# A change to a kernel

A Trainium2 kernel in raw Bass. Each change is traced through the code before it is run; then its result is given, and at the end why.

## The inputs

From the reference program:

~~~python
kernel_name = 'mk_gnn_preln_d2_gnn_r8_2fd842'
~~~

The reference program's inputs, by name, type and shape:

~~~text
x: float32 [6250, 128]
src: int32 [200000]
dst: int32 [200000]
edge_attr_128: float32 [200000, 128]
edge_weight: float32 [200000]
L0_gnn_W: float32 [128, 128]
L0_gnn_a: float32 [1, 256]
L1_gnn_W1: float32 [3, 128, 128]
L1_gnn_b1: float32 [3, 128]
L1_gnn_g_mlp: float32 [3, 128]
L1_gnn_be_mlp: float32 [3, 128]
L1_gnn_W2: float32 [3, 128, 128]
L1_gnn_b2: float32 [3, 128]
L1_gnn_g_out: float32 [3, 128]
L1_gnn_be_out: float32 [3, 128]
~~~

## The kernel

This version passes the check below. Parts that the changes do not touch are left out, as marked.

~~~python
from contextlib import ExitStack
import concourse.bass as bass
from concourse import mybir
ALU = mybir.AluOpType
ACT = mybir.ActivationFunctionType
AX = mybir.AxisListType
# ... lines 7 to 12 stand in the diff
NODES = 6250
EDGES = 200000
LAYERS = 3
BLOCKS = -(-NODES // P)
LAST = NODES - (BLOCKS - 1) * P
COLS = BLOCKS * P
CHUNK = 512
CHUNKS = -(-COLS // CHUNK)
BY_CHUNK = CHUNK // P
TAIL_BLOCKS = 3
SETTLE = 9
PART_LEAD = 2
ELU_AT = 5
TAIL_FROM = BLOCKS - TAIL_BLOCKS
# ... lines 27 to 32 stand in the diff
BY_BANK = CHUNK // ROW
FILLS = -(-BLOCKS // BY_BANK)
# ... lines 35 to 60 left out
G_TILES = 7
G_CHUNKS = BLOCKS // G_TILES
G_HALVES = 2 * G_CHUNKS
BUCKETS = 36
BANK = (0, 1, 2, 3, 4, 0, 1, 5, 2, 3, 0, 1, 4, 5)
HOT = (0, 1, 2, 3, 0, 1, 2)
BANKS, HOTS = max(BANK) + 1, max(HOT) + 1
def since(places):
# ... lines 69 to 77 stand in the diff
WINDOW_AT = 2
LOAD_AT = 6
# ... lines 80 to 82 left out
BY_UNIT = G_CHUNKS
G_UNITS = G_HALVES // BY_UNIT
# ... lines 85 to 87 left out
UNITS = WHOLE_UNITS + 1
# ... lines 89 to 92 left out
U_WINDOW = 64
OTHERS = GROUPS - BUCKETS
FAR_LOADED = 16 * (6 + 1 + REST_U + 2 + T - 1 - TAIL_T)
STEP = 1
# ... lines 97 to 109 left out
def build(nc, x, src, dst, edge_attr, edge_weight, W, a, W1, b1, g_mlp, be_mlp, W2, b2, g_out, be_out, out):
    ctx = ExitStack()
    with ctx:
        def sb(name, shape, dt=F32):
            return ctx.enter_context(nc.sbuf_tensor(name, shape, dt))
        def sem(name):
            return ctx.enter_context(nc.semaphore(name))
        att_rows = nc.dram_tensor("att_rows", (ATT_ROWS, PARTS * ROW), BF16).ap()
# ... lines 118 to 121 left out
        gin_rows = [nc.dram_tensor(f"gin_rows{n}", (NODES, D), F32).ap() for n in range(LAYERS)]
# ... lines 123 to 129 left out
        nodes = sb("nodes", [P, BLOCKS, D])
# ... lines 131 to 140 left out
        ident = sb("ident", [P, P])
# ... lines 142 to 145 left out
        lane_one = sb("lane_one", [P, 1])
# ... lines 147 to 152 left out
        stat = sb("stat", [P, 7, BLOCKS])
        ln = sb("ln", [P, BLOCKS, 6])
        ln_mv = sb("ln_mv", [P, BLOCKS, 2])
# ... lines 156 to 176 left out
        def placed(name, shape, dt, at):
            size = (2 if dt == BF16 else 4)
            for n in shape[1:]:
                size *= n
            end = at + -(-size // 32) * 32
            assert OVER <= at and end <= TOP, (name, at, end)
            return nc.alloc_sbuf_tensor_at(name, shape, dt, offset=at), end
        SORTED_AT = TOP - 42528
        low, at = placed("low", [P, 2, BLOCKS * GROUPS], F32, SORTED_AT)
        abuf, at = placed("abuf", [P, 2, HALF_T, D], F32, at)
        ridx, at = placed("ridx", [P, GROUPS, T], I32, at)
        att, at = placed("att", [P, BLOCKS, ROW], F32, SORTED_AT)
        unit_dst, at = placed("unit_dst", [P, UNITS, U], F32, at)
        far_by_group, at = placed("far_by_group", [P, OTHERS, T], F32, at)
        assert at <= TOP - 6368
        row_part = ridx[:, :, :].bitcast(F32)
        fld, at = placed("fld", [P, FIELDS, GROUPS, T], BF16, OVER)
        iota_b, at = placed("iota_b", [P, BLOCKS, T], BF16, at)
        hi_bf, at = placed("hi_bf", [P, GROUPS, T], BF16, at)
# ... lines 196 to 198 left out
        src_i, at = placed("src_i", [P, GROUPS, T], I32, SORT_AT)
        dst_i, at = placed("dst_i", [P, GROUPS, T], I32, at)
        wgt, at = placed("wgt", [P, GROUPS, T], F32, at)
        part_i, LAST_AT = placed("part_i", [P, GROUPS, T], I32, at)
        last_part, at = placed("last_part", [P, BLOCKS, ROW], BF16, LAST_AT)
        assert at <= SORTED_AT, (at, SORTED_AT, nc.sbuf_base)
        blk_hot = []
        at = SORT_AT
# ... lines 207 to 209 left out
        scan, at = placed("scan", [P, BLOCKS, OH_T], BF16, at)
        keep_mask, at = placed("keep_mask", [P, BLOCKS, OH_T], BF16, at)
        first_hot, at = placed("pos_hot0", [P, T, P], BF16, at)
        assert at <= LAST_AT, (at, LAST_AT)
        second_hot, at = placed("pos_hot1", [P, T, P], BF16, WORK_AT)
        pos_hot = (first_hot, second_hot)
        second_field, at = placed("field1", [P, FIELDS * BLOCKS, T], BF16, at)
        field = (sums[:, COLUMNS:COLUMNS + FIELDS * BLOCKS * T // 2].bitcast(BF16).rearrange("p (f t) -> p f t", t=T), second_field)
        stage, at = placed("stage", [P, 2, P], F32, at)
# ... lines 219 to 223 left out
        turned_hot, at = placed("turned_hot", [P, 2, GROUPS * P], BF16, OVER)
        val, at = placed("val", [P, A_SLOTS, A_TILES, SUM], F32, at)
        src_hot, at = placed("src_hot", [P, A_SLOTS, A_TILES, P], F32, at)
        h_win, at = placed("h_win", [P, GROUPS, PARTS * ROW], BF16, at)
        z, at = placed("z", [P, 3, A_SLOTS, A_TILES], F32, at)
        lx, at = placed("lx", [P, STEP, ROW], F32, at)
        ly, at = placed("ly", [P, STEP, ROW], F32, at)
        lhot, at = placed("lhot", [P, STEP, P], F32, at)
        lidx, at = placed("lidx", [P, 4, STEP], I32, at)
        lsm, at = placed("lsm", [P, 5, STEP], F32, at)
        own, at = placed("own", [P, TAIL_BLOCKS, D], F32, at)
        elu, at = placed("elu", [P, TAIL_BLOCKS, D], F32, at)
        places, at = placed("places", [P, GROUPS + 1], F32, at)
        list_f, at = placed("list_f", [1, GROUPS + 1], F32, at)
# ... lines 238 to 252 stand in the diff
        attr = sums[:, 0:COLS].rearrange("p (b d) -> p b d", d=D)
        left_over = sums[:, 0:COLUMNS].rearrange("p (g t) -> p g t", t=T)
        two_parts = agg0[:, 0:BLOCKS * ROW].bitcast(BF16).rearrange("p (b t c) -> p b t c", t=2, c=ROW)
        low_lo, low_w = low[:, 0, :], low[:, 1, :]
        ps = ctx.enter_context(nc.psum_tensor("ps", [P, 8, CHUNK], F32))
# ... lines 258 to 263 left out
        s_var, s_std, s_scaled = sem("variance_ready"), sem("deviation_ready"), sem("scale_ready")
        s_normed = [sem(f"normed{n}") for n in range(2)]
        s_turned, s_copied = sem("turned"), sem("turned_copied")
        TURNS = {t: k * CHUNKS for k, t in enumerate(["att_in", "gin_in"] + [f"gin_out{n}" for n in range(LAYERS)])}
# ... lines 268 to 279 left out
        s_thot, s_given, s_zl, s_ez, s_e = sem("turned_hot_ready"), sem("rows_given"), sem("leaky_ready"), sem("exp_ready"), sem("e_ready")
        s_shot, s_val, s_added, s_kept = sem("src_hot_ready"), sem("val_ready"), sem("val_summed"), sem("block_kept")
# ... lines 282 to 290 stand in the diff
        s_ug, s_ua = [sem(f"unit_gathered{k}") for k in range(2)], [sem(f"unit_attr_loaded{k}") for k in range(2)]
        s_uraw, s_umsg, s_uhot, s_usum, s_uagg = sem("unit_raw_ready"), sem("unit_message_ready"), sem("unit_hot_ready"), sem("unit_used"), sem("unit_added")
        s_lg = [{t: sem(f"gleft_{t}{n}") for t in ("loaded", "gathered", "raw", "msg", "hot", "win", "added", "done")} for n in range(LAYERS)]
# ... lines 294 to 296 left out
        s_out = sem("own_rows_loaded_then_out_stored")
# ... lines 298 to 300 left out
            return t[0:FULL * GE].rearrange("(g p t) -> p g t", p=P, t=T)
        def rows_of(t, c):
# ... lines 303 to 308 stand in the diff
            return [(b, LAST if b == BLOCKS - 1 else P) for b in range(4 * c, min(4 * c + 4, BLOCKS))]
        def chunks_before(n, m):
            return (2 * n + m) * CHUNKS
        def kept_by_dve(m, c):
            return m == 1 and c % 3 != 1
        def wait_kept(eng, n, m, c):
# ... lines 315 to 317 left out
            eng.wait_ge(s_mmv if by_dve else s_mmk, count)
        PIECES = ((0, 13), (13, 25), (25, 37), (37, BLOCKS))
        LEFT_READY, LAST_READY = (1, 2, 4, 6), (3, 5, 7, 8)
        ALL_ROWS = 16 * (2 * len(PIECES) + 1)
        def left_of(n):
            begin, end = PIECES[n]
# ... lines 324 to 341 left out
        def normed(eng, c):
            if c % 2 == 0:
                eng.wait_ge(s_normed[1], c // 2 + 1)
            else:
                eng.wait_ge(s_normed[0], CHUNKS + c // 2 + 1)
# ... lines 347 to 355 left out
        def of_place(n, g, k, whole, rest):
            p = half_place(k)
            of_layer = whole * len(range(p, UNITS, 2)) + (rest - whole if (UNITS - 1) % 2 == p else 0)
            last = rest if isinstance(g, int) and unit(g, k) == UNITS - 1 else whole
# ... lines 360 to 366 left out
        def window_at(reg):
# ... lines 368 to 379 stand in the diff
            sp.dma_start(nodes[0:LAST, BLOCKS - 1, :], x[whole:NODES]).then_inc(s_nodes, 16)
# ... lines 381 to 419 left out
            rows = att_rows[0:COLS].rearrange("(b p) c -> p b c", p=P)
            sp.dma_start(att_rows[COLS:ATT_ROWS], zeros[:, 0:PARTS * ROW // 2].bitcast(BF16)).then_inc(s_att_row, 16)
            def store_first(n):
                begin, end = PIECES[n]
# ... lines 424 to 466 left out
            def load_left(columns, done, freed):
                most = listed(rounds_i, slice(0, 1), GROUPS + 1)
                with sp.Fori(0, most) as j:
                    g, steps = listed(group_i, bass.ds(j, 1), GROUPS), listed(steps_i, bass.ds(j, 1), STEPS)
                    with sp.Fori(0, steps) as s:
                        sp.wait_ge(freed, STEPS * j + s + 1)
                        with nc.allow_non_contiguous_dma(reason="one edge to a partition"):
                            for to, of in columns:
                                sp.dma_start(to, of[:, bass.ds(g * T + s * STEP, STEP)]).then_inc(done, 16)
            load_left(((lidx[:, 0, :], left_src), (lidx[:, 1, :], left_dst), (lsm[:, 0, :], left_w), (lsm[:, 1, :], left_u)),
# ... lines 477 to 490 stand in the diff
                             slots[at, :, c * G_TILES * D:(c + 1) * G_TILES * D].rearrange("o p e -> (o p) e")).then_inc(s_attr[c], 16)
            def load_unit(n, i, k):
                sp.wait_ge(s_usum, n * UNITS + unit(i, k) - 1 + 2)
                u = unit(i, k)
                if isinstance(i, int) and u == UNITS - 1:
# ... lines 496 to 498 left out
                else:
                    of = edge_attr[UNITS_AT:REST_AT].rearrange("(u p k) d -> u p (k d)", p=P, k=U)
                    of = of[slice(u, u + 1) if isinstance(u, int) else bass.ds(u, 1)]
                    sp.dma_start(unit_attr[:, half_place(k), :, :].rearrange("p k d -> p (k d)"), of.rearrange("o p e -> (o p) e")).then_inc(s_ua[half_place(k)], 16)
            def load_group(n, i):
                for h in range(G_HALVES):
                    if h % 2 == 0:
                        load_chunk(n, i, h // 2)
                    if h % BY_UNIT == LOAD_AT and unit_at(i, h) is not None:
# ... lines 508 to 516 stand in the diff
                load_group(n, BUCKETS - 1)
                load_left(((gidx[:, 0, :], left_src), (gidx[:, 1, :], left_dst), (gidx[:, 2, :], left_eid), (gsm[:, 0, :], left_v)),
# ... lines 519 to 528 stand in the diff
            pool.memset(ident[:, :], 1.0)
            pool.memset(tri[:, :], 1.0).then_inc(s_const, 1)
            pool.wait_ge(s_const, 1)
            pool.affine_select(out=ident[:, :], in_=ident[:, :], compare_op=ALU.is_equal, fill=0.0,
# ... lines 533 to 548 left out
            for k in range(3):
                first = P - 2 * BLOCKS if k == 0 else 0
# ... lines 551 to 571 left out
            def gather_left(gathers, ready, each, done):
                most = listed(rounds_i, slice(0, 1), GROUPS + 1)
                with pool.Fori(0, most) as j:
                    steps = listed(steps_i, bass.ds(j, 1), STEPS)
                    with pool.Fori(0, steps) as s:
                        pool.wait_ge(ready, 16 * each * (STEPS * j + s + 1))
                        pool.sem_inc(s_pool, 1)
                        for k in range(STEP):
                            for to, of, idx in gathers:
                                pool.indirect_dma_start(out=to[:, k, :], out_offset=None, in_=of,
                                                        in_offset=bass.IndirectOffsetOnAxis(ap=idx[:, k:k + 1], axis=0)).then_inc(done, 16)
# ... lines 583 to 586 left out
            gather_left(((lx, h_rows, lidx[:, 1, :]), (ly, h_rows, lidx[:, 0, :])), s_la["loaded"], 4, s_la["gathered"])
            pool.wait_ge(s_kept, LEFT_AT + 2)
# ... lines 589 to 600 stand in the diff
                            gather_left(((gx, gin_rows[n], gidx[:, 0, :]), (gy, edge_attr, gidx[:, 2, :])), s_lg[n]["loaded"], 4, s_lg[n]["gathered"])
                        u = unit(i, k)
                        pool.wait_ge(s_uraw, n * UNITS + u - 1 + 2)
                        for t in range(tiles_of(i, k)):
                            half = G_HALVES * i + BY_UNIT * k + t - GATHER_LEAD
                            pool.wait_ge(s_used, G_HALVES * (n * BUCKETS + 1) + half)
                            pool.indirect_dma_start(out=unit_x[:, half_place(k), t, :], out_offset=None, in_=gin_rows[n],
                                                    in_offset=bass.IndirectOffsetOnAxis(ap=unit_src[:, u, t:t + 1], axis=0)).then_inc(s_ug[half_place(k)], 16)
        @block.scalar
        def _(act):
            act.wait_ge(s_w_turned, 1)
            act.activation(W_turned[:, :], ps[:, 7, 0:D], ACT.Copy).then_inc(s_w_kept, 1)
            act.wait_ge(s_w_turned, 2)
            act.activation(W_sb[:, D:ROW], ps[:, 7, 0:2], ACT.Copy).then_inc(s_w_kept, 1)
            act.wait_ge(s_var, 1)
            act.activation(stat[:, 4, :], stat[:, 3, :], ACT.Sqrt).then_inc(s_std, 1)
            for c in range(CHUNKS):
                act.wait_ge(s_turned, TURNS["att_in"] + c + 1)
# ... lines 619 to 725 left out
            def settle(p, more):
                act.wait_ge(s_elu, p + 2)
                act.activation(elu[:, 0, :], sums[:, p * SUM:p * SUM + D] if isinstance(p, int) else sums[:, bass.ds(p * SUM, D)], ACT.Exp).then_inc(s_expm, 1)
# ... lines 729 to 737 left out
            for c in range(A_CHUNKS):
                weigh(BLOCKS - 1, c, False)
                if c == ELU_AT:
                    settle(BLOCKS - 1 - LEFT_AT, False)
                    act.dma_start(own[:, :, :], h_rows[TAIL_FROM * P:COLS, 0:D].rearrange("(b p) c -> p b c", p=P)).then_inc(s_out, 16)
            act.wait_ge(s_elu, TAIL_FROM + 2)
            act.activation(elu[:, :, :], sums_of(TAIL_FROM, BLOCKS)[:, :, 0:D], ACT.Exp).then_inc(s_expm, 1)
            act.wait_ge(s_var, 2)
            act.activation(stat[:, 4, :], stat[:, 3, :], ACT.Sqrt).then_inc(s_std, 1)
# ... lines 747 to 753 stand in the diff
                w = width(c)
# ... lines 755 to 781 stand in the diff
                    act.activation(attr[:, first:first + tiles, :], attr[:, first:first + tiles, :], ACT.Relu).then_inc(s_msg, 1)
                def message_of_unit(i, k):
                    tiles = tiles_of(i, k)
                    act.wait_ge(s_uraw, n * UNITS + unit(i, k) + 1 + 2)
                    act.activation(unit_attr[:, half_place(k), 0:tiles, :], unit_attr[:, half_place(k), 0:tiles, :], ACT.Relu).then_inc(s_umsg, 1)
                def left_message():
                    with act.Fori(0, listed(rounds_i, slice(0, 1), GROUPS + 1)) as j:
# ... lines 789 to 807 stand in the diff
                group_of(BUCKETS - 1)
                def keep(m, c):
                    to, w = (flat, agg)[m], width(c)
                    act.wait_ge(s_mm, chunks_before(n, m) + c + 1)
                    act.activation(to[:, c * CHUNK:c * CHUNK + w], ps[:, 4 + c % 4, 0:w], ACT.Identity,
                                   bias=par[:, 3 * m, n:n + 1]).then_inc(s_mmk, 1)
                def normalise(m, c):
                    to, w = (flat, agg)[m], width(c)
# ... lines 816 to 821 stand in the diff
                    act.wait_ge(s_bnv, 2 * n + m + 1)
                    act.activation(bn_t[:, 1:2], bn_t[:, 0:1], ACT.Sqrt).then_inc(s_bns, 1)
                    act.wait_ge(s_bnp, 2 * n + m + 1)
                    for c in range(CHUNKS):
# ... lines 826 to 835 stand in the diff
            def link(ins):
                steps[0] += 1
                ins.then_inc(s_step, 1)
                vec.wait_ge(s_step, steps[0])
            def moments(begin):
                for b in range(begin, BLOCKS):
                    ins = vec.bn_stats(ln[:, b, :], nodes[:, b, :])
# ... lines 843 to 846 left out
                vec.tensor_scalar(stat[:, 3, :], ln_mv[:, :, 1], LN_EPS, None, ALU.add).then_inc(s_var, 1)
            vec.memset(zeros[:, :], 0.0)
            vec.memset(nodes[96:P, BLOCKS - 1, :], 0.0).then_inc(s_pad, 1)
# ... lines 850 to 904 left out
            def leave(n):
                begin, end = PIECES[n]
# ... lines 907 to 910 left out
            def last_of(n):
                begin, end = PIECES[n]
# ... lines 913 to 1006 left out
            def settle(p, c):
# ... lines 1008 to 1010 left out
                rows, total = sums[:, at], sums[:, slice(p * SUM + D, p * SUM + SUM) if isinstance(p, int) else bass.ds(p * SUM + D, 1)]
                node = nodes[:, slice(p, p + 1) if isinstance(p, int) else bass.ds(p, 1), :].rearrange("p o d -> p (o d)")
                done = SETTLE * p
# ... lines 1014 to 1099 left out
            vec.sem_inc(s_la["done"], 1)
            vec.wait_ge(s_list, 1)
            with vec.Fori(0, listed(rounds_i, slice(0, 1), GROUPS + 1)) as j:
                windows = listed(windows_i, bass.ds(j, 1), BLOCKS)
                with vec.Fori(0, listed(steps_i, bass.ds(j, 1), STEPS)) as s:
# ... lines 1105 to 1115 left out
                    with vec.Fori(0, windows) as w:
# ... lines 1117 to 1120 left out
                        part = sums[:, bass.ds(w * SUM, SUM)]
                        vec.tensor_tensor(part, part, ps[:, 7, 0:SUM], ALU.add).then_inc(s_la["added"], 1)
                        vec.wait_ge(s_la["added"], BLOCKS * q + w + 1)
                    vec.sem_inc(s_la["done"], 1)
# ... lines 1125 to 1131 left out
            rows = sums_of(TAIL_FROM, BLOCKS)
# ... lines 1133 to 1138 left out
            vec.wait_ge(s_out, 16 * OWN_LOADS)
# ... lines 1140 to 1147 left out
            link(vec.tensor_tensor(nodes[:, of, :], nodes[:, of, :], elu[:, :, :], ALU.add))
# ... lines 1149 to 1151 left out
            link(vec.reciprocal(stat[:, 5, :], stat[:, 4, :]))
            vec.scalar_tensor_tensor(stat[:, 6, :], ln_mv[:, :, 0], -1.0, stat[:, 5, :], ALU.mult, ALU.mult).then_inc(s_scaled, 1)
            vec.memset(agg[:, NODES:AGG_COLS], 0.0)
# ... lines 1155 to 1164 stand in the diff
            vec.sem_inc(s_agg, 1)
            vec.sem_inc(s_uraw, 2)
            vec.sem_inc(s_uagg, 1)
            vec.sem_inc(s_used, G_HALVES)
# ... lines 1169 to 1187 stand in the diff
                    vec.wait_ge(s_used, halves_before + G_HALVES * g + 2 * c + 2 - 2 * HOT_SINCE[c] + G_HALVES)
                    vec.tensor_tensor(dst_hot[:, HOT[c], :, :], iota_one[:, :].unsqueeze(1).to_broadcast([P, G_TILES, P]),
                                      dl.rearrange("p o b -> p (o b)").unsqueeze(2).to_broadcast([P, G_TILES, P]), ALU.is_equal).then_inc(s_dhot, 1)
                def add_attributes(i, h):
                    first, tiles = half_of(h)
                    if h % 2 == 0:
                        vec.wait_ge(s_attr[h // 2], 16 * (n * BUCKETS + i + 1))
                    vec.wait_ge(s_gath, halves_before + G_HALVES * i + h + 1 + G_HALVES)
                    vec.tensor_tensor(attr[:, first:first + tiles, :], ps[:, BANK[h], 0:tiles * D].rearrange("p (b d) -> p b d", d=D),
                                      attr[:, first:first + tiles, :], ALU.add).then_inc(s_pre, 1)
                def add_window(g):
                    vec.wait_ge(s_used, halves_before + G_HALVES * (g + 1) + G_HALVES)
                    base = vec.value_load(base_i[0:1, slice(g, g + 1) if isinstance(g, int) else bass.ds(g, 1)], min_val=0, max_val=NODES - 1)
                    part = agg[:, bass.ds(window_at(base), WINDOW)]
                    vec.tensor_tensor(part, part, ps[:, 7, 0:WINDOW], ALU.add).then_inc(s_agg, 1)
                def add_unit(i, k):
                    u, tiles = unit(i, k), tiles_of(i, k)
# ... lines 1205 to 1212 left out
                def add_unit_window(i, k):
# ... lines 1214 to 1217 left out
                    part = agg[:, bass.ds(window_at(base), U_WINDOW)]
                    vec.tensor_tensor(part, part, ps[:, 6, 0:U_WINDOW], ALU.add).then_inc(s_uagg, 1)
                def add_left():
                    with vec.Fori(0, listed(rounds_i, slice(0, 1), GROUPS + 1)) as j:
                        windows = listed(windows_i, bass.ds(j, 1), BLOCKS)
                        with vec.Fori(0, listed(steps_i, bass.ds(j, 1), STEPS)) as s:
# ... lines 1224 to 1227 left out
                            vec.tensor_tensor(gx[:, :, :], gx[:, :, :], gy[:, :, :], ALU.add).then_inc(s_lg[n]["raw"], 1)
                            with vec.Fori(0, windows) as w:
                                vec.wait_ge(s_lg[n]["raw"], q + 1)
                                vec.scalar_tensor_tensor(ghot[:, :, :], gsm[:, 1, :].unsqueeze(2).to_broadcast([P, STEP, P]), shifts[:, bass.ds(w, 1)],
                                                         iota_row[:, :].unsqueeze(1).to_broadcast([P, STEP, P]), ALU.subtract,
                                                         ALU.is_equal).then_inc(s_lg[n]["hot"], 1)
                                vec.wait_ge(s_lg[n]["win"], BLOCKS * q + w + 1)
                                part = agg[:, bass.ds(w * P, P)]
                                vec.tensor_tensor(part, part, ps[:, 6, 0:P], ALU.add).then_inc(s_lg[n]["added"], 1)
                                vec.wait_ge(s_lg[n]["added"], BLOCKS * q + w + 1)
                            vec.sem_inc(s_lg[n]["done"], 1)
                    vec.sem_inc(s_left_added, 1)
                def group_of(i, more, first=False):
                    last = isinstance(i, int) and i == BUCKETS - 1
                    for h in range(G_HALVES):
                        c = h // 2
                        if last and h == LAST_LEFT:
                            add_left()
                        if h % 2 == 0:
# ... lines 1247 to 1254 stand in the diff
                                turn_sources(i + 1, c + TURN_LEAD - G_HALVES // 2)
                        k = unit_at(i, h)
                        if h == WINDOW_AT and not first:
                            add_window(i - 1)
                        if h == BY_UNIT + KEEP_AT and unit_at(i, 0) is not None:
                            add_unit_window(i, 0)
                        if h == KEEP_AT and not (isinstance(i, int) and (i == 0 or unit_at(i - 1, BY_UNIT) is None)):
# ... lines 1262 to 1271 stand in the diff
                    group_of(i, True)
                group_of(BUCKETS - 1, False)
                add_window(BUCKETS - 1)
                add_unit_window(BUCKETS - 1, 1)
                def keep(m, c):
                    to, w = (flat, agg)[m], width(c)
# ... lines 1278 to 1280 left out
                for m in range(2):
# ... lines 1282 to 1284 left out
                    for c in range(CHUNKS):
# ... lines 1286 to 1289 left out
                        ins = vec.bn_stats(bn[:, c, :], to[:, c * CHUNK:c * CHUNK + w])
# ... lines 1291 to 1293 left out
                    vec.wait_ge(s_bns, 2 * n + m + 1)
                    link(vec.reciprocal(bn_t[:, 2:3], bn_t[:, 1:2]))
# ... lines 1296 to 1311 stand in the diff
                for c in range(CHUNKS):
                    ready(c)
                    if c >= 2:
                        pe.wait_ge(s_copied, TURNS[name] + c - 1)
                    for b, size in blocks_of(c):
                        ins = of(b, size, ps[:, 6 + c % 2, (b % 4) * P:(b % 4 + 1) * P])
                    ins.then_inc(s_turned, 1)
            pe.wait_ge(s_const, 2)
            pe.wait_ge(s_attw, 32)
            pe.transpose(ps[:, 7, 0:D], W_sb[:, 0:D], ident[:, :]).then_inc(s_w_turned, 1)
# ... lines 1322 to 1326 left out
            for b in range(BLOCKS):
                c = b // BY_BANK
                pe.wait_ge(s_copied, b // BY_CHUNK + 1)
# ... lines 1330 to 1418 left out
            def sum_left(ready, hot_ready, done, product):
                with pe.Fori(0, listed(rounds_i, slice(0, 1), GROUPS + 1)) as j:
                    windows = listed(windows_i, bass.ds(j, 1), BLOCKS)
                    with pe.Fori(0, listed(steps_i, bass.ds(j, 1), STEPS)) as s:
                        q = STEPS * j + s
                        with pe.Fori(0, windows) as w:
                            pe.wait_ge(ready, q + 1)
                            pe.wait_ge(hot_ready, BLOCKS * q + w + 1)
                            for k in range(STEP):
                                ins = product(k)
                            ins.then_inc(done, 1)
            pe.wait_ge(s_list, 1)
            sum_left(s_la["val"], s_la["hot"], s_la["win"],
                     lambda k: pe.matmul(ps[:, 7, 0:SUM], lhot[:, k, :], lx[:, k, 0:SUM], start=(k == 0), stop=(k == STEP - 1)))
# ... lines 1433 to 1439 stand in the diff
            pe.sem_inc(s_usum, 2)
            for n in range(LAYERS):
                pe.wait_ge(s_copied, TURNS["gin_in" if n == 0 else f"gin_out{n - 1}"] + CHUNKS)
                halves_before, units_before = n * BUCKETS * G_HALVES, n * UNITS
                def gather(i, h):
                    first, tiles = half_of(h)
                    if h % 2 == 0:
                        pe.wait_ge(s_sturned, (halves_before + G_HALVES * i + h) // 2 + 1 if isinstance(i, int)
# ... lines 1448 to 1459 stand in the diff
                    c = h // 2
                    pe.wait_ge(s_msg, halves_before + G_HALVES * i + h + 1)
                    if h % 2 == 0:
                        pe.wait_ge(s_dhot, halves_before // 2 + G_HALVES // 2 * i + c + 1)
# ... lines 1464 to 1470 left out
                def sum_unit(i, k):
                    u, tiles = unit(i, k), tiles_of(i, k)
# ... lines 1473 to 1482 left out
                def group_of(i, more):
                    last = isinstance(i, int) and i == BUCKETS - 1
                    for h in range(G_HALVES):
                        if last and h == LAST_LEFT:
                            sum_left_messages()
                        if h + G_LEAD < G_HALVES:
                            gather(i, h + G_LEAD)
                        elif more:
                            gather(i + 1, h + G_LEAD - G_HALVES)
                        sum_half(i, h)
                        if h % BY_UNIT == SUM_AT and unit_at(i, h) is not None:
                            if last and unit_at(i, h) == 1:
                                pe.wait_ge(s_left_added, n + 1)
                            sum_unit(i, unit_at(i, h))
                for h in range(G_LEAD):
                    gather(0, h)
                group_of(0, True)
                group_of(1, True)
                with pe.Fori(2, BUCKETS - 1) as i:
                    group_of(i, True)
# ... lines 1503 to 1509 stand in the diff
                        w = width(c)
# ... lines 1511 to 1514 left out
                        pe.matmul(ps[:, 4 + c % 4, 0:w], w_sb[:, n, :], of[:, c * CHUNK:c * CHUNK + w],
# ... lines 1516 to 1535 left out
~~~

## The check

Each version is built for the chip and then run in the instruction-level simulator with its race detector on. The run must end, and the outputs must be finite and agree with the reference within bounds. A version can fail by a data race, a semaphore race, a deadlock, NaN or inf, wrong values, a read of memory that it has not written, or a refusal by the build. The simulator fills memory that was never written with NaN and refuses most reads of bytes that still belong to an earlier tile.

## Change 1, to the kernel above

~~~diff
--- before.py
+++ after.py
@@ -7,6 +7,7 @@
 F32 = mybir.dt.float32
 I32 = mybir.dt.int32
 BF16 = mybir.dt.bfloat16
+F32R = mybir.dt.float32r
 RED = bass.bass_isa.ReduceOp
 P = 128
 D = 128
@@ -27,6 +28,7 @@
 OWN_LOADS = BLOCKS - TAIL_BLOCKS + 1
 WINDOW = 128
 PARTS = 3
+HALVES = 2
 ROW = D + 2
 SUM = D + 1
 S1, S2 = D, D + 1
@@ -69,9 +71,10 @@
     n = len(places)
     return [next(d for d in range(1, n + 1) if places[(k - d) % n] == places[k]) for k in range(n)]
 BANK_SINCE, HOT_SINCE = since(BANK), since(HOT)
+STAGES = 7
 G_LEAD = 3
 FIRST = 4
-TURN_LEAD = 3
+TURN_LEAD = min(HOT_SINCE)
 ADD_AT = 3
 SUM_AT = 4
 KEEP_AT = 0
@@ -238,15 +241,18 @@
         assert at <= SORTED_AT, (at, SORTED_AT, nc.sbuf_base)
         agg, at = placed("agg", [P, AGG_COLS], F32, OVER)
         flat, at = placed("flat", [P, COLS], F32, at)
-        x_parts, end = placed("x_parts", [P, PARTS, BLOCKS, D], BF16, at)
+        x_high, end = placed("x_high", [P, BLOCKS, D], F32R, at - 4 * COLS)
+        x_low, end = placed("x_low", [P, BLOCKS, D], F32R, at)
         dst_hot, at = placed("dst_hot", [P, HOTS, G_TILES, P], F32, end)
-        src_turned, at = placed("src_turned", [P, BLOCKS * P], BF16, at)
+        src_rows, at = placed("src_rows", [P, BLOCKS * P], BF16, at)
+        src_turned, at = placed("src_turned", [P, HOTS, G_TILES * P], F32R, at)
+        x_stage, _ = placed("x_stage", [P, STAGES, CHUNK], F32, at)
         unit_x, at = placed("unit_x", [P, 2, U, D], F32, at)
         unit_attr, at = placed("unit_attr", [P, 2, U, D], F32, at)
         unit_hot, at = placed("unit_hot", [P, 2, U, U_WINDOW], F32, at)
-        ghot, at = placed("ghot", [P, STEP, P], F32, at)
-        gx, at = placed("gx", [P, STEP, D], F32, at)
-        gy, at = placed("gy", [P, STEP, D], F32, at)
+        of_moments, of_stat = ln[:, :, :].rearrange("p b s -> p (b s)"), stat[:, :, :].rearrange("p k b -> p (k b)")
+        gx, gy = (of_moments[:, k * D:(k + STEP) * D].rearrange("p (s d) -> p s d", d=D) for k in range(2))
+        ghot = of_stat[:, 0:STEP * P].rearrange("p (s d) -> p s d", d=P)
         gidx, at = placed("gidx", [P, 3, STEP], I32, at)
         gsm, at = placed("gsm", [P, 2, STEP], F32, at)
         work = sums[:, 0:COLS]
@@ -282,9 +288,9 @@
         s_z = sem("z_ready")
         s_elu, s_expm, s_settled = sem("elu_in_ready"), sem("elu_exp_ready"), sem("block_settled")
         s_la = {t: sem(f"left_{t}") for t in ("loaded", "gathered", "z", "zl", "ez", "e", "val", "hot", "win", "added", "done", "masked")}
-        s_gin_row = sem("gin_rows_stored")
+        s_gin_row = [sem(f"gin_rows_stored{k}") for k in range(2)]
         s_lo, s_attr = s_win[0:G_CHUNKS], [sem(f"slot_attr_loaded{c}") for c in range(G_CHUNKS)]
-        s_part, s_rest, s_last = sem("part_ready"), sem("rest_ready"), sem("last_part_ready")
+        s_high, s_low = sem("high_part_ready"), sem("low_part_ready")
         s_sturned, s_gath, s_pre, s_msg, s_dhot = sem("src_turned_ready"), sem("rows_gathered"), sem("message_summed"), sem("message_ready"), sem("dst_hot_ready")
         s_used, s_agg = sem("message_used"), sem("window_added")
         s_far = sem("units_loaded_then_far_edges_stored")
@@ -303,6 +309,17 @@
             if c == CHUNKS - 1:
                 return t[0:LAST, c * CHUNK:c * CHUNK + D]
             return t[:, c * CHUNK:(c + 1) * CHUNK].rearrange("p (b d) -> p b d", d=D)
+        def staged(c):
+            if c == CHUNKS - 1:
+                return x_stage[0:LAST, c % STAGES, 0:D]
+            return x_stage[:, c % STAGES, :].rearrange("p (b d) -> p b d", d=D)
+        def part_of(t, c):
+            return t[0:LAST, BLOCKS - 1, :] if c == CHUNKS - 1 else t[:, BY_CHUNK * c:BY_CHUNK * (c + 1), :]
+        def rows_stored(n, c):
+            return 16 * (n * len(range(c % 2, CHUNKS, 2)) + c // 2 + 1)
+        def all_stored(eng, n):
+            for c in (CHUNKS - 2, CHUNKS - 1):
+                eng.wait_ge(s_gin_row[c % 2], rows_stored(n, c))
         def width(c):
             return min(CHUNK, NODES - c * CHUNK)
         def blocks_of(c):
@@ -368,12 +385,18 @@
             return nc.s_assert_within(reg, 0, NODES - 1, skip_runtime_bounds_check_because="a window begins at a destination")
         @block.sync
         def _(sp):
-            def store_rows(to, ready, done):
+            def store_rows(n, of, ready):
                 for c in range(CHUNKS):
                     ready(c)
-                    rows = to[c * CHUNK:min((c + 1) * CHUNK, NODES)]
-                    sp.dma_start(rows if c == CHUNKS - 1 else rows.rearrange("(b p) d -> p b d", p=P),
-                                 rows_of(flat, c)).then_inc(done, 16)
+                    if c >= 2:
+                        sp.wait_ge(s_gin_row[c % 2], rows_stored(n, c - 2))
+                    rows = gin_rows[n][c * CHUNK:min((c + 1) * CHUNK, NODES)]
+                    sp.dma_start(rows if c == CHUNKS - 1 else rows.rearrange("(b p) d -> p b d", p=P), of(c)).then_inc(s_gin_row[c % 2], 16)
+            def store_out(ready):
+                for c in range(CHUNKS):
+                    ready(c)
+                    rows = out[c * CHUNK:min((c + 1) * CHUNK, NODES)]
+                    sp.dma_start(rows if c == CHUNKS - 1 else rows.rearrange("(b p) d -> p b d", p=P), rows_of(flat, c)).then_inc(s_out, 16)
             sp.wait_ge(s_pad, 1)
             whole = (BLOCKS - 1) * P
             sp.dma_start(nodes[:, 0:BLOCKS - 1, :], x[0:whole].rearrange("(b p) d -> p b d", p=P)).then_inc(s_nodes, 16)
@@ -477,14 +500,15 @@
                       s_la["loaded"], s_la["done"])
             for k in range(LOADS_THEN, len(loads)):
                 load_half(k)
-            store_rows(gin_rows[0], lambda c: normed(sp, c), s_gin_row)
+            store_rows(0, lambda c: rows_of(work, c), lambda c: normed(sp, c))
             slots = attr_table[0:TRASH].rearrange("(g p b) d -> g p (b d)", p=P, b=BLOCKS)
             sources = rows_by_group.rearrange("g b s -> g (b s)")
             def load_chunk(n, g, c):
                 at = slice(g, g + 1) if isinstance(g, int) else bass.ds(g, 1)
                 done = n * BUCKETS + g
-                sp.wait_ge(s_gath, G_HALVES * done + 2 * c + 2 - G_HALVES + G_HALVES)
-                sp.dma_start(src_turned[:, c * G_TILES * P:(c + 1) * G_TILES * P],
+                if not isinstance(g, int) or done > 0:
+                    sp.wait_ge(s_sturned, G_CHUNKS * done + c + 1 - G_CHUNKS)
+                sp.dma_start(src_rows[:, c * G_TILES * P:(c + 1) * G_TILES * P],
                              sources[at, c * G_TILES * P:(c + 1) * G_TILES * P].rearrange("o e -> (o e)").partition_broadcast(P)).then_inc(s_lo[c], 16)
                 sp.wait_ge(s_used, G_HALVES * done + 2 * c + 2 - G_HALVES + G_HALVES)
                 sp.dma_start(attr[:, c * G_TILES:(c + 1) * G_TILES, :].rearrange("p b d -> p (b d)"),
@@ -508,9 +532,14 @@
                         load_unit(n, i, unit_at(i, h))
             for k in range(2):
                 sp.wait_ge(s_scat[k], scattered(len(loads) - 1 - (len(loads) - 1 - k) % 2))
-            sp.wait_ge(s_var, 2)
+            sp.wait_ge(s_turned, TURNS["gin_in"] + CHUNKS)
+            sp.wait_ge(s_low, CHUNKS)
+            all_stored(sp, 0)
             load_group(0, 0)
             for n in range(LAYERS):
+                if n > 0:
+                    sp.wait_ge(s_low, CHUNKS * (n + 1))
+                    all_stored(sp, n)
                 load_group(n, 1)
                 with sp.Fori(2, BUCKETS - 1) as i:
                     load_group(n, i)
@@ -519,10 +548,9 @@
                           s_lg[n]["loaded"], s_lg[n]["done"])
                 if n + 1 < LAYERS:
                     load_group(n + 1, 0)
-                to, done = (gin_rows[n + 1], s_gin_row) if n + 1 < LAYERS else (out, s_out)
-                store_rows(to, lambda c: sp.wait_ge(s_copied, TURNS[f"gin_out{n}"] + c + 1), done)
-            for n in range(LAYERS):
-                sp.wait_ge(s_gin_row, 16 * CHUNKS * (n + 1))
+                    store_rows(n + 1, staged, lambda c: sp.wait_ge(s_copied, TURNS[f"gin_out{n}"] + c + 1))
+                else:
+                    store_out(lambda c: sp.wait_ge(s_copied, TURNS[f"gin_out{n}"] + c + 1))
             sp.wait_ge(s_out, 16 * (CHUNKS + OWN_LOADS))
         @block.gpsimd
         def _(pool):
@@ -589,12 +617,8 @@
             for k in range(LOADS_THEN, len(loads)):
                 scatter_half(k)
             for n in range(LAYERS):
-                for c in range(G_CHUNKS):
-                    of = slice(c * G_TILES, (c + 1) * G_TILES)
-                    pool.wait_ge(s_part, 2 * (G_CHUNKS * n + c) + 2)
-                    pool.tensor_tensor(x_parts[:, 2, of, :], unit_x[:, c % 2, :, :], x_parts[:, 1, of, :], ALU.subtract).then_inc(s_last, 1)
-                pool.wait_ge(s_last, G_CHUNKS * (n + 1))
-                pool.wait_ge(s_gin_row, 16 * CHUNKS * (n + 1))
+                pool.wait_ge(s_low, CHUNKS * (n + 1))
+                all_stored(pool, n)
                 for i in range(BUCKETS):
                     for k in [unit_at(i, h) for h in range(0, G_HALVES, BY_UNIT) if unit_at(i, h) is not None]:
                         if i == BUCKETS - 1 and k == 1:
@@ -747,7 +771,7 @@
             act.wait_ge(s_scaled, 1)
             for c in range(0, CHUNKS, 2):
                 for b, _ in blocks_of(c):
-                    ins = act.activation(flat[:, b * D:(b + 1) * D], nodes[:, b, :], ACT.Relu, bias=stat[:, 6, b:b + 1], scale=stat[:, 5, b:b + 1])
+                    ins = act.activation(work[:, b * D:(b + 1) * D], nodes[:, b, :], ACT.Relu, bias=stat[:, 6, b:b + 1], scale=stat[:, 5, b:b + 1])
                 ins.then_inc(s_normed[1], 1)
             def keep_columns(c):
                 act.wait_ge(s_turned, TURNS["gin_in"] + c + 1)
@@ -755,27 +779,12 @@
                 act.activation(agg[:, c * CHUNK:c * CHUNK + w], ps[:, 6 + c % 2, 0:w], ACT.Copy).then_inc(s_copied, 1)
             act.wait_ge(s_small, 128)
             for n in range(LAYERS):
-                rows = flat[:, :].rearrange("p (b d) -> p b d", d=D)
-                def first_part(c):
-                    of = slice(c * G_TILES, (c + 1) * G_TILES)
-                    last = min((c + 1) * G_TILES - 1, BLOCKS - 1) // BY_CHUNK
-                    if n == 0:
-                        for t in (last - 1, last):
-                            normed(act, t)
-                    else:
-                        act.wait_ge(s_copied, TURNS[f"gin_out{n - 1}"] + last + 1)
-                    act.activation(x_parts[:, 0, of, :], rows[:, of, :], ACT.Copy).then_inc(s_part, 1)
-                def second_part(c):
-                    of = slice(c * G_TILES, (c + 1) * G_TILES)
-                    act.wait_ge(s_rest, G_CHUNKS * n + c + 1)
-                    act.activation(x_parts[:, 1, of, :], unit_x[:, c % 2, :, :], ACT.Copy).then_inc(s_part, 1)
-                first_part(0)
-                for c in range(PART_LEAD):
-                    if n == 0:
-                        for t in range(c * CHUNKS // PART_LEAD, (c + 1) * CHUNKS // PART_LEAD):
-                            keep_columns(t)
-                    second_part(c)
-                    first_part(c + 1)
+                if n == 0:
+                    for c in range(CHUNKS):
+                        normed(act, c)
+                        of = slice(BY_CHUNK * c, min(BY_CHUNK * (c + 1), BLOCKS))
+                        act.activation(x_high[:, of, :], work.rearrange("p (b d) -> p b d", d=D)[:, of, :], ACT.Copy).then_inc(s_high, 1)
+                        keep_columns(c)
                 def message(i, h):
                     first, tiles = half_of(h)
                     act.wait_ge(s_pre, G_HALVES * n * BUCKETS + G_HALVES * i + h + 1 + BANKS)
@@ -789,19 +798,14 @@
                         with act.Fori(0, listed(steps_i, bass.ds(j, 1), STEPS)) as s:
                             act.wait_ge(s_lg[n]["raw"], STEPS * j + s + 1)
                             act.activation(gx[:, :, :], gx[:, :, :], ACT.Relu).then_inc(s_lg[n]["msg"], 1)
-                def group_of(i, parts=False):
+                def group_of(i):
                     for h in range(G_HALVES):
                         if isinstance(i, int) and i == BUCKETS - 1 and h == LAST_LEFT:
                             left_message()
                         message(i, h)
-                        c = h // 2 + PART_LEAD
-                        if parts and h % 2 == 1 and c < G_CHUNKS:
-                            second_part(c)
-                            if c + 1 < G_CHUNKS:
-                                first_part(c + 1)
                         if h % BY_UNIT == ADD_AT and unit_at(i, h) is not None:
                             message_of_unit(i, unit_at(i, h))
-                group_of(0, True)
+                group_of(0)
                 group_of(1)
                 with act.Fori(2, BUCKETS - 1) as i:
                     group_of(i)
@@ -816,6 +820,9 @@
                     act.activation(to[:, c * CHUNK:c * CHUNK + w], to[:, c * CHUNK:c * CHUNK + w],
                                    ACT.Identity if m == 1 and n == LAYERS - 1 else ACT.Relu,
                                    bias=bn_t[:, 5:6], scale=bn_t[:, 3:4]).then_inc(s_act, 1)
+                def high_part(c):
+                    act.wait_ge(s_copied, TURNS[f"gin_out{n}"] + c + 1)
+                    act.activation(part_of(x_high, c), staged(c), ACT.Copy).then_inc(s_high, 1)
                 for c in range(CHUNKS):
                     keep(0, c)
                 for m in range(2):
@@ -826,10 +833,15 @@
                         normalise(m, c)
                         if m == 0 and c >= 2 and not kept_by_dve(1, c - 2):
                             keep(1, c - 2)
+                        if m == 1 and c >= 2 and n + 1 < LAYERS:
+                            high_part(c - 2)
                     if m == 0:
                         for c in range(CHUNKS - 2, CHUNKS):
                             if not kept_by_dve(1, c):
                                 keep(1, c)
+                    elif n + 1 < LAYERS:
+                        for c in range(CHUNKS - 2, CHUNKS):
+                            high_part(c)
         @block.vector
         def _(vec):
             steps = [0]
@@ -1155,10 +1167,10 @@
             for c in range(1, CHUNKS, 2):
                 last = min((c + 1) * BY_CHUNK, BLOCKS)
                 for b in range(c * BY_CHUNK, last):
-                    ins = vec.tensor_scalar(flat[:, b * D:(b + 1) * D], nodes[:, b, :], ln_mv[:, b, 0:1], stat[:, 5, b:b + 1],
+                    ins = vec.tensor_scalar(work[:, b * D:(b + 1) * D], nodes[:, b, :], ln_mv[:, b, 0:1], stat[:, 5, b:b + 1],
                                             ALU.subtract, ALU.mult)
                 link(ins)
-                rows = flat[:, c * CHUNK:last * D]
+                rows = work[:, c * CHUNK:last * D]
                 vec.tensor_scalar(rows, rows, 0.0, None, ALU.max).then_inc(s_normed[0], 1)
             vec.wait_ge(s_small, 128)
             vec.sem_inc(s_pre, BANKS)
@@ -1169,19 +1181,17 @@
             for k in range(2):
                 vec.wait_ge(s_scat[k], scattered(len(loads) - 1 - (len(loads) - 1 - k) % 2))
             for n in range(LAYERS):
-                rows = flat[:, :].rearrange("p (b d) -> p b d", d=D)
                 halves_before, units_before = n * BUCKETS * G_HALVES, n * UNITS
                 vec.sem_inc(s_lg[n]["done"], 1)
-                def rest(c):
-                    of = slice(c * G_TILES, (c + 1) * G_TILES)
-                    vec.wait_ge(s_part, 2 * G_CHUNKS * n + (1 if c == 0 else 2 * c + 1))
-                    if c >= 2:
-                        vec.wait_ge(s_last, G_CHUNKS * n + c - 1)
-                    vec.tensor_tensor(unit_x[:, c % 2, :, :], rows[:, of, :], x_parts[:, 0, of, :], ALU.subtract).then_inc(s_rest, 1)
+                def low_part(c):
+                    vec.wait_ge(s_high, c + 1)
+                    of = slice(BY_CHUNK * c, min(BY_CHUNK * (c + 1), BLOCKS))
+                    vec.tensor_tensor(x_low[:, of, :], work.rearrange("p (b d) -> p b d", d=D)[:, of, :], x_high[:, of, :], ALU.subtract).then_inc(s_low, 1)
                 def turn_sources(i, c):
-                    of = src_turned[:, c * G_TILES * P:(c + 1) * G_TILES * P]
                     vec.wait_ge(s_lo[c], 16 * (n * BUCKETS + i + 1 + A_TILES))
-                    vec.tensor_scalar(of, of, lane_one[:, 0:1], None, ALU.is_equal).then_inc(s_sturned, 1)
+                    vec.wait_ge(s_gath, halves_before + G_HALVES * i + 2 * c + 2 - 2 * HOT_SINCE[c] + G_HALVES)
+                    vec.tensor_scalar(src_turned[:, HOT[c], :], src_rows[:, c * G_TILES * P:(c + 1) * G_TILES * P], lane_one[:, 0:1], None,
+                                      ALU.is_equal).then_inc(s_sturned, 1)
                 def point_targets(g, c):
                     dl = dl_slot[:, :].rearrange("p (b g) -> p g b", g=BUCKETS)
                     dl = dl[:, g:g + 1, c * G_TILES:(c + 1) * G_TILES] if isinstance(g, int) else dl[:, bass.ds(g, 1), c * G_TILES:(c + 1) * G_TILES]
@@ -1247,8 +1257,6 @@
                             point_targets(i, c)
                         add_attributes(i, h)
                         if h % 2 == 1:
-                            if first and c + PART_LEAD < G_CHUNKS:
-                                rest(c + PART_LEAD)
                             if c + TURN_LEAD < G_HALVES // 2:
                                 turn_sources(i, c + TURN_LEAD)
                             elif more:
@@ -1262,10 +1270,11 @@
                             add_unit_window(i - 1, 1)
                         if h % BY_UNIT == ADD_AT and k is not None:
                             add_unit(i, k)
-                rest(0)
+                if n == 0:
+                    for c in range(CHUNKS):
+                        low_part(c)
                 for c in range(TURN_LEAD):
                     turn_sources(0, c)
-                rest(1)
                 group_of(0, True, first=True)
                 group_of(1, True)
                 with vec.Fori(2, BUCKETS - 1) as i:
@@ -1296,16 +1305,25 @@
                     link(vec.tensor_tensor(bn_t[:, 3:4], bn_t[:, 2:3], par[:, 3 * m + 1, n:n + 1], ALU.mult))
                     link(vec.tensor_tensor(bn_t[:, 4:5], bn_mv[:, 0:1], bn_t[:, 3:4], ALU.mult))
                     vec.tensor_tensor(bn_t[:, 5:6], par[:, 3 * m + 2, n:n + 1], bn_t[:, 4:5], ALU.subtract).then_inc(s_bnp, 1)
+                def low_of_staged(c):
+                    vec.wait_ge(s_high, CHUNKS * (n + 1) + c + 1)
+                    vec.wait_ge(s_copied, TURNS[f"gin_out{n}"] + c + 1)
+                    vec.tensor_tensor(part_of(x_low, c), staged(c), part_of(x_high, c), ALU.subtract).then_inc(s_low, 1)
                 name = f"gin_out{n}"
                 for c in range(CHUNKS):
                     vec.wait_ge(s_turned, TURNS[name] + c + 1)
                     of = ps[0:LAST, 6 + c % 2, 0:D] if c == CHUNKS - 1 else ps[:, 6 + c % 2, :].rearrange("p (b d) -> p b d", d=D)
                     if n == LAYERS - 1:
                         at = nodes[0:LAST, BLOCKS - 1, :] if c == CHUNKS - 1 else nodes[:, BY_CHUNK * c:BY_CHUNK * (c + 1), :]
-                        ins = vec.tensor_tensor(rows_of(flat, c), of, at, ALU.add)
+                        vec.tensor_tensor(rows_of(flat, c), of, at, ALU.add).then_inc(s_copied, 1)
                     else:
-                        ins = vec.tensor_copy(rows_of(flat, c), of)
-                    ins.then_inc(s_copied, 1)
+                        if c >= STAGES:
+                            vec.wait_ge(s_gin_row[(c - STAGES) % 2], rows_stored(n + 1, c - STAGES))
+                        vec.tensor_copy(staged(c), of).then_inc(s_copied, 1)
+                        if c >= 1:
+                            low_of_staged(c - 1)
+                if n + 1 < LAYERS:
+                    low_of_staged(CHUNKS - 1)
         @block.tensor
         def _(pe):
             def turn(name, of, ready):
@@ -1433,7 +1451,7 @@
             with pe.Fori(LEFT_AT, BLOCKS - 1) as b:
                 block_of(b, True)
             block_of(BLOCKS - 1, False)
-            turn("gin_in", lambda b, size, to: pe.transpose(to[:, 0:P], flat[:, b * D:(b + 1) * D], ident[:, :]),
+            turn("gin_in", lambda b, size, to: pe.transpose(to[:, 0:P], work[:, b * D:(b + 1) * D], ident[:, :]),
                  lambda c: normed(pe, c))
             pe.wait_ge(s_small, 128)
             pe.sem_inc(s_gath, G_HALVES)
@@ -1448,12 +1466,12 @@
                                    else halves_before // 2 + G_HALVES // 2 * i + h // 2 + 1)
                     pe.wait_ge(s_pre, halves_before + G_HALVES * i + h + 1 - BANK_SINCE[h] + BANKS)
                     if isinstance(i, int) and i == 0 and h < G_HALVES:
-                        pe.wait_ge(s_last, G_CHUNKS * n + h // 2 + 1)
+                        pe.wait_ge(s_low, CHUNKS * n + (first + tiles - 1) // BY_CHUNK + 1)
                     for k in range(tiles):
                         b = first + k
-                        for part in range(PARTS):
-                            ins = pe.matmul(ps[:, BANK[h], k * D:(k + 1) * D], src_turned[:, b * P:(b + 1) * P], x_parts[:, part, b, :],
-                                            start=(k == 0 and part == 0), stop=(k == tiles - 1 and part == PARTS - 1))
+                        hot = src_turned[:, HOT[h // 2], b % G_TILES * P:(b % G_TILES + 1) * P]
+                        pe.matmul(ps[:, BANK[h], k * D:(k + 1) * D], hot, x_high[:, b, :], start=(k == 0), stop=False)
+                        ins = pe.matmul(ps[:, BANK[h], k * D:(k + 1) * D], hot, x_low[:, b, :], start=False, stop=(k == tiles - 1))
                     ins.then_inc(s_gath, 1)
                 def sum_half(i, h):
                     first, tiles = half_of(h)
@@ -1503,7 +1521,6 @@
                 group_of(BUCKETS - 1, False)
                 pe.wait_ge(s_agg, (n + 1) * BUCKETS + 1)
                 pe.wait_ge(s_uagg, (n + 1) * UNITS + 1)
-                pe.wait_ge(s_gin_row, 16 * CHUNKS * (n + 1))
                 for m in range(2):
                     of, w_sb = (agg, W1_sb) if m == 0 else (flat, W2_sb)
                     for c in range(CHUNKS):
~~~

### Trace

1. The hunks in order.
- Constants: F32R, HALVES (unused in the printed lines), STAGES = 7, TURN_LEAD = min(HOT_SINCE).
- Layout: x_parts becomes x_high (at `at - 4 * COLS`) and x_low. src_turned becomes src_rows (BF16) plus a four-slot F32R src_turned. x_stage shares an address with unit_x. gx, gy and ghot become views of ln and stat.
- Semaphores: s_gin_row becomes two; s_part, s_rest and s_last become s_high and s_low.
- Helpers: staged, part_of, rows_stored, all_stored.
- SP: store_rows is split from store_out, and load_chunk and the layer-start waits change.
- Pool: third-part subtractions go; it waits on s_low and all_stored.
- ACT: normalised rows go to work, x_high copies are added, and high_part is added.
- DVE: low_part, a slotted turn_sources, and staging with low_of_staged.
- PE: transposes read work, the gather uses two F32R products, and the s_gin_row wait before the MLP goes.

2. Layout. BLOCKS = 49, COLS = 6272, CHUNKS = 13, LAST = 106. x_high is 25088 bytes and lies exactly on flat. x_low takes 25088 where x_parts took 37632. src_turned adds 4*7*128*4 = 14336, and ghot, gx and gy give back 1536. Net growth is +256 bytes. OVER, AGG_COLS and TOP are not printed, so the total cannot be formed. Four semaphores leave and four arrive.

3. Views. ln has 49*6 = 294 columns, and gx uses 0:128 and gy 128:256. stat has 343 columns and ghot uses 128. The last printed uses of ln and stat are in the normalisation before layer 0. gx is first gathered in group 35, after Pool's `pool.wait_ge(s_low, CHUNKS * (n + 1))`, far behind s_scaled and s_normed. Both fit.

4. Is work, which is sums[:, 0:COLS], free when ACT and DVE write it? ACT begins after `act.wait_ge(s_scaled, 1)`, which DVE signals after the moment operations and the last ELU operations that consume sums. SP's first attr load follows s_turned (PE transposes), s_low 13 (DVE, and through s_high ACT), and all_stored(sp, 0) (the row DMAs). All four kinds of reader are covered.

5. Store semaphores. Parity 0 has 7 chunks and parity 1 has 6. rows_stored(0,12) = 16*7 and rows_stored(0,11) = 16*6; layer 1, chunk 0 gives 16*8. Store c waits for c-2, so one DMA is in flight per semaphore and partial increments of two DMAs cannot mix, the hazard the Trainium skill's DMA page describes. At a layer change all_stored has already emptied both.

6. Layer 0 parts. ACT for c = 0..12 waits for normed, copies x_high, then keep_columns(c) frees banks 6/7. PE's turn at c waits for copy c-2, so the chain advances. DVE's low_part(c) waits for s_high c+1, and its own odd-chunk writes are complete by that signal. s_low ends at 13.

7. Slots of src_turned. HOT = (0,1,2,3,0,1,2) gives since = (3,3,3,7,4,4,4), so TURN_LEAD stays 3. First trips wait for s_gath 10, 12 and 14; PE adds 14 after the gin_in turn. Chunk 3 waits 2*3+2-14+14 = 8, and chunk 4 waits 10-8+14 = 16, which is chunk 0's two halves. After half 9 of group i, DVE turns (i+1, 0), waiting for 14(i+1)+2-6+14 = 14i+24. Its add_attributes at h = 9 already waited for 14i+10+14, the same number. No cycle and no early overwrite.

8. src_rows. For done = 1, c = 0, SP waits for s_sturned 1; for done = 36, c = 6, it waits 252, the last conversion of layer 0. Each wait names the conversion that last read that chunk. SP's interleaved attr load waits for s_used of the previous group, which is behind DVE's lead: turn (i+1,1) at c = 5 needs only s_used of chunk 0 in group i.

9. PE gather. Group 0, h = 0 waits for s_low 13n + (first+tiles-1)//4 + 1, and the last half needs 13n+13. Both operands are float32r, written under that dtype, and the output is fp32 PSUM. start is set only at k = 0's high product. By the Trainium skill's PSUM page it clears the whole bank's bits, so each later block's high product overwrites its columns and its low product adds. That is one group per bank, as wanted. 0/1 times high plus low restores the value.

10. Could flat overwrite x_high too soon? keep(0, c) waits for s_mm, and PE runs those matmuls after every gather and after s_agg. Later high_part writes x_high inside the m = 1 loop. bn_t for m = 1 exists only after all its matmuls, the readers of flat, have ended.

11. What do rows 106..127 of block 48 hold in layer 1? part_of writes rows 0:106. The rest of x_high keeps hidden MLP values in columns 6144:6250 and old high parts in 6250:6272; x_low keeps layer 0 rows. All are written and finite, and a source below 6250 never selects them, so they contribute zero. Whether the builder objects to fp32 bytes aliased under float32r is not shown.

12. Staging ring. At c = 7, DVE waits for s_gin_row[0] at rows_stored(n+1, 0). ACT's read of chunk 0 was observed by low_of_staged(0) through s_high 13(n+1)+1. low_of_staged also waits for s_copied on DVE's own staging write. At c = 12, slot 5 held chunk 5, whose low part is proved complete by low_of_staged(7)'s wait for the later copy 7, and whose store is waited for.

13. Progress there: ACT normalises c, then high_part(c-2) needs the copy of c-2, which needs transposes of already normalised chunks, high parts that ACT has already issued and, from chunk 7 on, the row store of the chunk that held its slot. DVE copies c, then needs high_part(c-1), which ACT reaches after normalise(1, c+1); that normalise needs nothing further from DVE in its printed lines. At the end ACT runs 11 and 12. No cycle.

14. x_stage covers unit_x and, for U = 7, unit_attr (7168 bytes each). SP issues load_group(n+1, 0) before staging is done. Would it load a unit? The lines defining unit_at are left out, but the guard `i == 0 or unit_at(i - 1, BY_UNIT) is None` is only needed if group 0 has no unit. From group 1 on, SP waits for s_low and all_stored, and Pool waits for the same before gathering unit_x. The staging writes follow s_turned of gin_out, behind sum_unit on PE. Ordered, given that reading of unit_at.

15. The removed PE wait protected flat against the row DMA. Rows now leave from work or x_stage, so nothing reads flat by DMA until store_out, after the last layer.

16. Weighing. No printed line leads to a fault. The riskiest new access is the x_stage overlay on unit_x and unit_attr, closed by `sp.wait_ge(s_low, CHUNKS * (n + 1))` and all_stored ahead of load_group(n, 1). What remains is the unseen space total, unit_at for group 0, and the float32r aliasing. The forecast is a pass.

Verdict before the run: it passes the check (chance of passing: 77 in 100).

### Result

The version read memory that it had not written, or went out of bounds.

~~~text
RuntimeError: Attempt to read data for sbuf tensor x_high_92 (id: 94) accessed memory that's potentially conflicting with
  - flat_91 (line 186, 
~~~

## Trying a fix

Step 11 found these bytes: `x_high` rows 106 to 127 of block 48. The message names `x_high_92` as read and `flat_91` as conflicting, then is cut; 186 is a source line. The gather must contract over `LAST` rows there, which also drops stale `x_low` rows.

~~~diff
--- before.py
+++ after.py
@@ -1470,7 +1470,8 @@
                     for k in range(tiles):
                         b = first + k
-                        hot = src_turned[:, HOT[h // 2], b % G_TILES * P:(b % G_TILES + 1) * P]
-                        pe.matmul(ps[:, BANK[h], k * D:(k + 1) * D], hot, x_high[:, b, :], start=(k == 0), stop=False)
-                        ins = pe.matmul(ps[:, BANK[h], k * D:(k + 1) * D], hot, x_low[:, b, :], start=False, stop=(k == tiles - 1))
+                        rows = LAST if b == BLOCKS - 1 else P
+                        hot = src_turned[0:rows, HOT[h // 2], b % G_TILES * P:(b % G_TILES + 1) * P]
+                        pe.matmul(ps[:, BANK[h], k * D:(k + 1) * D], hot, x_high[0:rows, b, :], start=(k == 0), stop=False)
+                        ins = pe.matmul(ps[:, BANK[h], k * D:(k + 1) * D], hot, x_low[0:rows, b, :], start=False, stop=(k == tiles - 1))
                     ins.then_inc(s_gath, 1)
                 def sum_half(i, h):
~~~

Block 48 is now read only on the 106 partitions that `part_of` rewrites after `flat`. Real sources never select the other rows, so the sums stay the same, and no space or semaphore count changes. All 128 output rows are still produced. The risks are a builder objection to float32r operands on 106 partitions, and a later fault in the `x_stage` overlay that this stop hid. A pass is likelier than not. Chance of passing: 82 in 100.

The patched version passed the check.

The run confirms that the 106-row contraction removes the refused read; the patched version was not run on a chip. It removes the read that the check refuses, without added order or lost overlap; the sums should stay the same, since the dropped rows were only ever multiplied by zero, and the float32r operands built and ran. The forecast's "read only on the 106 partitions" holds for the gather: in layer 0 `low_part` still reads `x_high[:, of, :]` on all 128, just after ACT wrote them. The run reported no other fault.

## Why change 1 failed

The deciding rule is the check's own: the simulator refuses most reads of bytes that still belong to an earlier tile. The refused read is the gather's read of block 48: the patch changes nothing else, and it passes. By the printed order, the first such read after `flat` is that of group 0, half 13, in layer 1. `flat` took columns 6144:6250 of block 48 on all partitions in layer 0's MLP, through ACT's `keep(0, c)` and `normalise`, and `high_part(12)` took back only the first `LAST` rows.

On a chip the stale rows are finite MLP values, and a source below 6250 never selects local row 106 or above, so each is multiplied by zero. Likely only the checker objects; not run. `x_parts` had its own bytes and was written on all partitions from `flat`.

The trace in hindsight. Step 11 went wrong. It found the exact bytes and then closed them with "All are written and finite". Finite was tested; ownership was not. Three printed places decide it: the placement at `at - 4 * COLS`, `part_of` stopping at `LAST`, and the matmul reading `x_high[:, b, :]` over 128 partitions. The step left only a doubt about float32r aliasing, but the dtype is beside the point: the patched version keeps that aliasing and passes.

Step 9 repeats the gap: "written under that dtype" holds for layer 0 and fails for block 48 of `x_high` afterwards. Step 10 checked only that neither `x_high` nor `flat` is overwritten too soon, not whether the later write covers everything `flat` had taken. Step 16's "No printed line leads to a fault" is false, and it ranked the `x_stage` overlay as riskiest, while the `x_high` overlay held the fault. The zero product in step 11 still stands as a reason why the values would not change.

To carry over. When a change places a tile over another and both are used again in each layer, compare the partitions and columns rewritten under the new name with those the next reader takes, the short last block above all. Finite stale values do not satisfy a check of ownership.
